# A change to a kernel

A Trainium2 kernel in raw Bass. Each change is traced through the code before it is run; then its result is given, and at the end why.

## The inputs

From the reference program:

~~~python
kernel_name = 'mk_early_fusion_d1_tok_img768_r4_1a9aac'
~~~

The reference program's inputs, by name, type and shape:

~~~text
x: float32 [2, 3, 64, 64]
txt: float32 [2, 128, 192]
L0_tok_W0: float32 [64, 48]
L0_tok_b0: float32 [64]
L0_tok_W1: float32 [64, 192]
L0_tok_b1: float32 [64]
L0_tok_W2: float32 [64, 768]
L0_tok_b2: float32 [64]
L0_tok_Wf: float32 [192, 192]
L0_tok_bf: float32 [192]
L0_tok_idx0: int32 [4096]
L0_tok_idx1: int32 [1024]
L0_tok_idx2: int32 [256]
L0_attn_w_qkv: float32 [192, 576]
L0_attn_b_qkv: float32 [576]
L0_attn_w_out: float32 [192, 192]
L0_attn_b_out: float32 [192]
L0_ffn_w_router: float32 [4, 192]
L0_ffn_gamma1: float32 [192]
L0_ffn_beta1: float32 [192]
L0_ffn_w1: float32 [1344, 192]
L0_ffn_b1: float32 [1344]
L0_ffn_w2: float32 [384, 960]
L0_ffn_b2: float32 [384]
~~~

## The kernel

This version passes the check below. Parts that the changes do not touch are left out, as marked.

~~~python
from contextlib import ExitStack
import numpy as np
import concourse.bass as bass
from concourse import mybir
F32 = mybir.dt.float32
F32R = mybir.dt.float32r
BF16 = mybir.dt.bfloat16
U32 = mybir.dt.uint32
ALU = mybir.AluOpType
ACT = mybir.ActivationFunctionType
AX_X = mybir.AxisListType.X
P = 128
B = 2
IMG = 64
CH = 3
GP = 16
EMBED = 64
D = 192
D2 = D - P
IMG_TOK = 256
TXT_TOK = 128
SEQ = IMG_TOK + TXT_TOK
TOK = B * SEQ
NT = TOK // P
TB = SEQ // P
H = 12
HD = D // H
SLOT = 64
PAIRS = H // 2
HEADS = B * H
GROUP = 4
GROUPS = HEADS // GROUP
STEPS = HEADS // 2
AHEAD = 4
LAST = STEPS + 1
PROBS = 8
VS = 32
UNITS = 2
SCORES = 3
END = STEPS * TB + 3
LATE_SLOT = 1
FILL_SLOT = 5
TURN_SLOT = 26
PROJECT_SLOT = 27
NORM_SLOT = 31
X_SLOT = 32
Y_SLOT = 34
ROUTE_SLOT = 33
ROW_SLOT = 36
LUMPS = ((0, 2), (2, 3))
TURN_BANKS = ((1, 3), (4, 5))
END_BANKS = (4, 5, 6)
ROUTER_BANKS = ((1, 3), (2, 6))
Y_BANKS = ((0, 2), (0, 3))
LOGIT_BANK = (1, 7)
ROW_BANK = (3, 7)
SPREAD_BANKS = ((1, 3), (6, 7))
COUNT_BANK = (6, 4)
COEF_BANKS = ((1, 3), (5, 7))
PICK_BANK = 4
DOWN_BANK = (6, 7, 6, 7, 6, 7)
MLP = 4 * D
MT = MLP // P
E = 4
CAP = SEQ // 2
ORDER = (2, 5, 0, 3, 1, 4)
BLOCKS = [0, 24, 48, 96, 192]
KC = MT + 2
SMALL = 512 + E * P + D + 1
FIRST = (("eye", P), ("qkv_a", 3 * D), ("qkv_b", 3 * D))
LATER = (("interp1", 512), ("pick", 16), ("small", SMALL), ("w1", 2 * EMBED), ("w2", 8 * EMBED), ("w0", B * 96), ("tok_bias", 3),
         ("wf", 3 * D), ("b0", P))
EXPERTS = (("wout_a", D), ("wout_b", D), ("wr_a", E), ("wr_b", E), ("gb_a", 2), ("gb_b", 2), ("fc1_a", MLP), ("fc1_b", MLP))
def columns(parts, name):
    at = 0
    for part, n in parts:
        if part == name:
            return slice(at, at + n)
        at += n
    raise KeyError(name)
def width(parts):
    return sum(n for _, n in parts)
def constants():
# ... lines 84 to 101 left out
    at = 512 + E * P
# ... lines 103 to 106 left out
def ring_uses():
    uses = []
    for slot in range(-AHEAD * TB, END):
        step, i = divmod(slot, TB)
        if step + AHEAD < STEPS:
            uses.append(("S", step + AHEAD, i))
        if maxima_due(step, i) is not None:
            uses.append(("M", maxima_due(step, i)))
        if output_due(step, i) is not None:
            uses.append(("O", output_due(step, i)))
    return uses
def group_due(slot, first):
    g, rest = divmod(slot - first, 2 * TB)
    return g if rest == 0 and 0 <= g < GROUPS - 1 else None
def maxima_due(step, i):
    slot = step * TB + i + 2 * (AHEAD - 2)
    return slot // (2 * TB) if slot % (2 * TB) == 0 and 0 <= slot < GROUPS * 2 * TB else None
# ... lines 124 to 130 left out
def copy_due(step, i):
    slot = step * TB + i
    return GROUPS - 1 if slot == STEPS * TB + 2 else group_due(slot, 2 * TB + 4)
def output_due(step, i):
    slot = step * TB + i
    return GROUPS - 1 if slot == STEPS * TB + 2 else group_due(slot, 4 * TB)
def norm_due(step, i):
    slot = step * TB + i
    return GROUPS - 1 if slot == STEPS * TB + 2 else group_due(slot, 4 * TB + 1)
def turn_order():
    order = [("in", t) for t in range(NT)]
    for b in range(B):
        order += [("A0", b), ("X", b), ("Y", b)]
    return order + [("A1", 0)] + [("end", p) for p in range(TB)]
def early_fusion(nc, rows0, rows1, rows2, index, txt, first, later, experts, halves, second, out):
    uses = ring_uses()
    bank_of = {u: 2 * (n % UNITS) for n, u in enumerate(uses)}
    use_at = {u: n for n, u in enumerate(uses)}
    assert {bank_of["O", g] for g in range(GROUPS - 2, GROUPS)} == set(Y_BANKS[0])
    turn_at = {u: n for n, u in enumerate(turn_order())}
    with ExitStack() as ctx:
        def sb(name, shape, dt=F32):
            return ctx.enter_context(nc.sbuf_tensor(name, shape, dt))
        def sem(name):
            return ctx.enter_context(nc.semaphore(name))
        psum = ctx.enter_context(nc.psum_tensor("psum", [P, 8, 512], F32))
        first_sb = sb("first_sb", [P, width(FIRST)])
        later_sb = sb("later_sb", [P, width(LATER)])
        experts_sb = sb("experts_sb", [P, width(EXPERTS)])
        def of_first(name, rows=P):
            return first_sb[0:rows, columns(FIRST, name)]
        def of_later(name, rows=P):
            return later_sb[0:rows, columns(LATER, name)]
        def of_experts(name, rows=P):
            return experts_sb[0:rows, columns(EXPERTS, name)]
        eye = of_first("eye")
        interp1 = of_later("interp1")
        small_sb = of_later("small")
        interp2 = small_sb[0:32, 0:512]
        eye_bf = sb("eye_bf", [P, P], BF16)
        pick_col = sb("pick_col", [P, 15], BF16)
        spread = sb("spread", [3 * E, E, P], BF16)
        masks = sb("masks", [E, D + 1], BF16)
        ix = sb("ix", [P, 42], U32)
        ix1, ix2, ix0 = ix[:, 0:8], ix[:, 8:10], ix[:, 10:42]
        w0_sb = of_later("w0", EMBED).rearrange("p (b c) -> p b c", b=B)
        w0f = sb("w0f", [96, B, D])
        b0_sb = of_later("b0", EMBED + 1)
        w1_sb = of_later("w1", 96).rearrange("p (j d) -> p j d", j=2)
        w2_sb = of_later("w2", 96).rearrange("p (j d) -> p j d", j=8)
        tok_bias_sb = of_later("tok_bias", EMBED)
        wf_sb = of_later("wf", EMBED + 1).rearrange("p (l d) -> p l d", l=3)
        wqkv_a = of_first("qkv_a")
        wqkv_b = of_first("qkv_b", D2 + 1)
        wout_a = of_experts("wout_a")
        wout_b = of_experts("wout_b", D2 + 1)
        wr_a = of_experts("wr_a")
        wr_b = of_experts("wr_b", D2)
        gb_a = of_experts("gb_a")
        gb_b = of_experts("gb_b", D2)
        fc1_a = of_experts("fc1_a")
        fc1_b = of_experts("fc1_b", D2 + 1)
        fc2_sb = sb("fc2_sb", [P, KC, D])
        gelu = sb("gelu", [P, MT, TOK])
        gat0 = sb("gat0", [P, 32, 6])
        gat1 = sb("gat1", [P, 8, 24])
        gat2 = sb("gat2", [P, 2, 96])
        turned0 = sb("turned0", [96, 2, P])
        own1 = sb("own1", [P, B, 8, 12])
        own2 = sb("own2", [P, B, 2, 48])
        turned1 = sb("turned1", [96, 2, B, 64])
        turned2 = sb("turned2", [96, 8, B, 16])
        level1_t = sb("level1_t", [EMBED, P])
        level2_t = sb("level2_t", [EMBED, 32])
        level1 = sb("level1", [P, D])
        level2 = sb("level2", [32, D])
        fc2_b = gelu[:, 4:MT, :].rearrange("p c n -> p (c n)").rearrange("p (c d) -> p c d", c=KC)
        hid = sb("hid", [P, NT, D])
        xn = sb("xn", [P, NT, D])
# ... lines 210 to 216 left out
        x_a = sb("x_a", [P, TOK])
        x_b = sb("x_b", [D2 + 1, TOK])
# ... lines 219 to 225 left out
        prob = sb("prob", [P, PROBS, TB, SEQ])
# ... lines 227 to 232 left out
        xf_a, xf_b = att_a, att_b
        top = sb("top", [P, NT])
        gate = sb("gate", [P, NT, E])
        gsum = sb("gsum", [P, NT])
        part = sb("part", [P, NT, 3, E], BF16)
        rest = sb("rest", [P, NT, 2, E])
        gate_rows = sb("gate_rows", [3 * E, NT, P], BF16)
        ones_row = sb("ones_row", [E, SEQ])
        beats = prob[:, 2:4].rearrange("p h t n -> p (h t n)").bitcast(BF16).rearrange("p (a n) -> p a n", n=SEQ)
        inside = prob[0:E, 0, 1, :]
        last_rank = sb("last_rank", [E, 1])
        room = sb("room", [E, 1])
        at_edge = prob[0:E, 0, 2, :]
        place = prob[0:E, 1, 0, :]
        chosen = sb("chosen", [E, B, SEQ], BF16)
        weight = sb("weight", [P, NT, E])
        weight_d = xn
        acc = hid
        mlp = y0
        gate_all = gelu[:, 0:E, :].rearrange("p c (b n) -> p b c n", b=B)
        z = y0
        in_idx = sem("in_idx")
        in_tok = sem("in_tok")
        in_txt = sem("in_txt")
        in_qkv = sem("in_qkv")
        in_out = sem("in_out")
        in_fc2 = sem("in_fc2")
        got1 = sem("got1")
        got2 = sem("got2")
        got0 = [sem(f"got0_{part}") for part in range(2)]
        consts_ready = sem("consts_ready")
        v_zeroed = sem("v_zeroed")
        apart = sem("apart")
        folded = sem("folded")
        image_turned = sem("image_turned")
        image_done = sem("image_done")
        image_copied = sem("image_copied")
        v_done = sem("v_done")
# ... lines 271 to 282 left out
        pe_turn = sem("pe_turn")
# ... lines 284 to 328 left out
        def tile_count(layer, pair, i, a):
            return (layer * STEPS + pair) * 2 * TB + 2 * i + a + 1
        def slot_count(layer, pair, i):
            return (layer * STEPS + pair) * TB + i + 1
        def v_bank(layer, t):
            if layer == 0 and t == NT - 1:
                return 3
            return 2 + layer * (t % 2)
        def qk_bank(layer, t):
            return 4 if layer == 0 and t == NT - 1 else t % 2
        @block.sync
        def _(sp):
            sp.dma_start(ix[:], index).then_inc(in_idx, 16)
            sp.dma_start(hid[:, TB - 1:NT:TB, :], txt.rearrange("p (b d) -> p b d", b=B)).then_inc(in_txt, 16)
            sp.dma_start(first_sb[:], first).then_inc(in_qkv, 16)
            sp.dma_start(later_sb[:], later).then_inc(in_tok, 16)
            sp.wait_ge(got0[0], GP * 16)
            sp.dma_start(experts_sb[:], experts).then_inc(in_out, 16)
            for half, dst in enumerate((fc2_sb, fc2_b)):
                sp.dma_start(dst[:], halves[half].rearrange("p (c d) -> p c d", c=KC)).then_inc(in_fc2, 16)
            sp.wait_ge(qkv_done, NT)
            sp.dma_start(first_sb[:, columns(FIRST, "qkv_a").start:columns(FIRST, "qkv_b").stop], second).then_inc(in_qkv, 16)
            for layer in range(2):
                for g in range(GROUPS):
                    sp.wait_ge(rows_ready, layer * GROUPS + g + 1)
                    for n in range(0, GROUP, 2):
                        b, h = divmod(g * GROUP + n, H)
                        sp.dma_start(q_t[3 * HD:SLOT + 3 * HD + 1:SLOT, h // 2, b * SEQ:(b + 1) * SEQ].bitcast(F32),
                                     max_row[n:n + 2, g % 2, :].bitcast(F32)).then_inc(rows_in[layer][g], 16)
            for n in range(2 + TB):
                b = n // 2 if n < 2 else 1
                low, high = LUMPS[n] if b == 0 else (n - 2, n - 1)
                sp.wait_ge(z_ready, n + 1)
                sp.dma_start(out[b, low * P:high * P, :].rearrange("(t p) d -> p t d", p=P),
                             z[:, b * TB + low:b * TB + high, :]).then_inc(stored, 16)
            sp.wait_ge(stored, 16 * (2 + TB))
        @block.gpsimd
        def _(pool):
            pool.memset(x_b[D2:D2 + 1, :], 1.0).then_inc(ones_ready, 1)
            pool.wait_ge(ones_ready, 1)
            pool.memset(att_b[D2:D2 + 1, :], 1.0).then_inc(ones_ready, 1)
            pool.wait_ge(ones_ready, 2)
            pool.wait_ge(in_idx, 16)
            def gather(dst, rows, index, done):
                nc.gpsimd.indirect_dma_start(
                    out=dst, out_offset=None, in_=rows,
                    in_offset=bass.IndirectOffsetOnAxis(ap=index, axis=0)).then_inc(done, 16)
            def root(n, tiles, norms=1):
                pool.wait_ge(mv_ready, n + 1)
                pool.tensor_tensor(rstd[:, 0:norms, tiles], var_eps[:, 0:norms, tiles], half[:, 0:norms, tiles],
                                   ALU.pow).then_inc(rstd_ready, 1)
            for j in range(8):
                gather(gat1[:, j, :], rows1, ix1[:, j:j + 1], got1)
                if j == 1:
                    root(0, slice(2, NT, TB))
            for j in range(2):
                gather(gat2[:, j, :], rows2, ix2[:, j:j + 1], got2)
            for j in range(32):
                gather(gat0[:, j, :], rows0, ix0[:, j:j + 1], got0[j // GP])
            root(2, slice(1, NT, TB))
            for b in range(B):
                root(3 + b, slice(b * TB, (b + 1) * TB), 2)
            pool.wait_ge(weight_ready, 1)
            for t in range(NT):
                pool.wait_ge(mlp_copied, t + 1)
                pool.tensor_tensor(mlp[:, t, :], mlp[:, t, :], weight_d[:, t, :], ALU.mult).then_inc(mlp_weighted, 1)
                pool.wait_ge(mlp_weighted, t + 1)
                pool.tensor_tensor(acc[:, t, :], acc[:, t, :], mlp[:, t, :], ALU.add).then_inc(mlp_added, 1)
        @block.tensor
        def _(pe):
            mm = nc.tensor.matmul
            def fold_pixels():
                pe.wait_ge(in_tok, 16)
                pe.wait_ge(turned, 2)
                for b in range(B):
                    last = mm(psum[0:96, 4, b * D:(b + 1) * D], w0_sb[:, b, :], wf_sb[0:EMBED, 0, :], start=True, stop=True)
                last.then_inc(folded, 1)
            def coarse_levels():
                for done, n in ((high_ready, 4), (low_ready, 2)):
                    pe.wait_ge(done, n)
                pe.wait_ge(apart, 2)
                for b in range(B):
                    nc.tensor.transpose(psum[0:96, 0, b * P:(b + 1) * P], own1[:, b].rearrange("p j c -> p (j c)"), eye)
                for b in range(B):
                    last = nc.tensor.transpose(psum[0:96, 1, b * P:(b + 1) * P], own2[:, b].rearrange("p j c -> p (j c)"), eye)
                last.then_inc(pe_tok, 1)
                pe.wait_ge(ev_tok, 1)
                for jh in range(2):
                    mm(psum[0:EMBED, 2, 0:P], w1_sb[:, jh, :], turned1[:, jh].rearrange("p b g -> p (b g)"),
                       start=jh == 0, stop=jh == 1)
                pe.wait_ge(ev_level, 1)
                for jh in range(8):
                    last = mm(psum[0:EMBED, 4, 0:32], w2_sb[:, jh, :], turned2[:, jh].rearrange("p b g -> p (b g)"),
                              start=jh == 0, stop=jh == 7)
                last.then_inc(pe_tok, 1)
                pe.wait_ge(ev_level, 3)
                mm(psum[:, 0, 0:D], level1_t[:], wf_sb[0:EMBED, 1, :], start=True, stop=True)
                mm(psum[0:32, 1, 0:D], level2_t[:], wf_sb[0:EMBED, 2, :], start=True, stop=True).then_inc(pe_tok, 1)
                pe.wait_ge(ev_tok, 2)
                pe.wait_ge(ev_level, 4)
            def image_base(gt):
                if gt:
                    pe.wait_ge(image_copied, gt)
                mm(psum[:, 3, 0:B * D], b0_sb[:], wf_sb[:, 0:1, :].to_broadcast([EMBED + 1, B, D]), start=True, stop=False)
                for b in range(B):
                    tok = slice((2 * b + gt) * P, (2 * b + gt + 1) * P)
                    at = psum[:, 3, b * D:(b + 1) * D]
                    mm(at, interp1[:, tok], level1[:], start=False, stop=False)
                    mm(at, interp2[:, tok], level2[:], start=False, stop=False)
            def turn_image(gt):
                if gt:
                    pe.wait_ge(turned, 2 + 2 * gt)
                    for n in range(8):
                        keep_clock(4)
                pe.wait_ge(got0[gt], GP * 16)
                nc.tensor.transpose(psum[0:96, 4, 0:P], gat0[:, GP * gt:GP * (gt + 1), :].rearrange("p j c -> p (j c)"),
                                    eye).then_inc(image_turned, 1)
            def image_pixels(gt):
                pe.wait_ge(ev_level, 5 + gt)
                mm(psum[:, 3, 0:B * D], turned0[:, gt, :], w0f[:], start=False, stop=True).then_inc(image_done, 1)
            def turn(src, t, bank, done):
                nc.tensor.transpose(psum[:, bank, 0:P], src[:, t, 0:P], eye)
                nc.tensor.transpose(psum[0:D2, bank, P:2 * P], src[:, t, P:D], eye).then_inc(done, 1)
            def stack_copied(n, u):
                if u == 1:
                    pe.wait_ge(stack_ready_v, n + 1)
                else:
                    pe.wait_ge(stack_ready, 2 * n + (u > 0) + 1)
# ... lines 457 to 467 left out
            def stacks(layer, t):
                pe.wait_ge(high_ready, 2 * (layer * NT + t + 1))
                pe.wait_ge(low_ready, layer * NT + t + 1)
                for u in range(3):
                    stack(layer, t, u)
            def turn_input(t):
                pe.wait_ge(xn_ready, t + 1)
                if t >= 1:
                    pe.wait_ge(turned, t)
                if t >= 4:
                    pe.wait_ge(ev_level, 6)
                turn(xn, ORDER[t], 4, pe_turn)
            def project_tile(layer, t):
                project_values(layer, t)
                project_keys(layer, t)
            def project_values(layer, t):
                n = layer * NT + t
                if layer == 0:
                    pe.wait_ge(turned, t + 1)
                else:
                    pe.wait_ge(hin_ready, t // TB + 1)
                    if t == 0:
                        pe.wait_ge(turned, turn_at["Y", 1] + 1)
                tile = ORDER[t] if layer == 0 else t
                tok = slice(tile * P, (tile + 1) * P)
                if n == NT - 1:
                    pe.wait_ge(image_copied, 2)
                elif n >= 1:
                    pe.wait_ge(v_copied, n - layer)
                bank = v_bank(layer, t)
                mm(psum[:, bank, 0:D], x_a[:, tok], wqkv_a[:, 2 * D:3 * D], start=True, stop=False)
                mm(psum[:, bank, 0:D], x_b[:, tok], wqkv_b[:, 2 * D:3 * D], start=False, stop=True).then_inc(v_done, 1)
            def project_keys(layer, t):
                n = layer * NT + t
                tile = ORDER[t] if layer == 0 else t
                tok = slice(tile * P, (tile + 1) * P)
                if t >= 2:
                    pe.wait_ge(high_ready, 2 * (n - 1))
                    pe.wait_ge(low_ready, n - 1)
                bank = qk_bank(layer, t)
                mm(psum[:, bank, 0:2 * D], x_a[:, tok], wqkv_a[:, 0:2 * D], start=True, stop=False)
                mm(psum[:, bank, 0:2 * D], x_b[:, tok], wqkv_b[:, 0:2 * D], start=False, stop=True).then_inc(qkv_done, 1)
            def project_text():
                turn_input(0)
                turn_input(1)
                project_tile(0, 0)
                project_tile(0, 1)
                fold_pixels()
            def project_images():
                turn_input(2)
                turn_input(3)
                project_tile(0, 2)
                project_tile(0, 3)
                image_base(1)
                stacks(0, 2)
                turn_image(1)
                stacks(0, 3)
                image_pixels(1)
                for n in range(5):
                    keep_clock(4)
                turn_input(4)
                turn_input(5)
                project_tile(0, 4)
                project_tile(0, 5)
                stacks(0, 4)
            def project_experts():
# ... lines 534 to 538 left out
                stacks(1, NT - 1)
            def keep_clock(bank):
                mm(psum[:, bank, 0:256], eye, later_sb[:, 0:256], start=True, stop=True)
            def feed_forward_down(t, chunks):
                pe.wait_ge(gelu_ready, (t // TB + 1) * MT)
                if t == 0:
# ... lines 545 to 552 left out
            def turn_lump(src, b, banks):
                for p in range(TB):
                    t = b * TB + p
                    nc.tensor.transpose(psum[:, banks[0], p * P:(p + 1) * P], src[:, t, 0:P], eye)
                    last = nc.tensor.transpose(psum[0:D2, banks[1], p * P:(p + 1) * P], src[:, t, P:D], eye)
                last.then_inc(pe_turn, 1)
            def turn_router(b):
                pe.wait_ge(xn_ready, NT + (b + 1) * TB)
                turn_lump(xn, b, ROUTER_BANKS[b])
            def turn_expert(b):
                pe.wait_ge(y_ready, (b + 1) * TB)
                turn_lump(y0, b, Y_BANKS[b])
# ... lines 565 to 587 left out
            def count(b, n):
                pe.wait_ge(beats_ready, b * E * TB + n + 1)
                e = n // TB
                mm(psum[0:E, COUNT_BANK[b], 0:SEQ], pick_col[:, 7 - e:7 - e + E], beats[:, n, :],
                   start=n == 0, stop=n == E * TB - 1).then_inc(counted, 1)
# ... lines 593 to 678 left out
                def turn_end(p):
                    pe.wait_ge(norm_ready, 2 * GROUPS + p)
                    t = TB + p
                    nc.tensor.transpose(psum[:, END_BANKS[p], 0:P], att[:, t, 0:P], eye)
                    nc.tensor.transpose(psum[0:D2, END_BANKS[p], P:2 * P], att[:, t, P:D], eye).then_inc(pe_turn, 1)
                def project_end(p):
                    pe.wait_ge(turned, turn_at["end", p] + 1)
                    tok = slice((TB + p) * P, (TB + p + 1) * P)
                    mm(psum[:, p, 0:D], att_a[:, tok], fc2_sb[:, MT, :], start=True, stop=False)
                    mm(psum[:, p, 0:D], att_b[:, tok], fc2_sb[0:D2 + 1, MT + 1, :], start=False, stop=True).then_inc(fc2_done, 1)
# ... lines 689 to 769 left out
                    spread_gate(0, 2)
                    spread_gate(0, 3)
                    for n in range(E * TB):
                        count(0, n)
                for lump in range(2):
                    project_output(1, lump)
            pe.wait_ge(in_qkv, 16)
            pe.wait_ge(ones_ready, 2)
            project_text()
            coarse_levels()
            image_base(0)
            turn_image(0)
            image_pixels(0)
            stacks(0, 0)
            stacks(0, 1)
            project_images()
            pe.wait_ge(in_out, 16)
            attention(0)
            pe.wait_ge(gate_all_ready, E)
# ... lines 789 to 817 left out
                feed_forward_down(t, range(MT))
            coefficients(1)
            feed_forward_down(TB - 1, range(MT))
            project_experts()
            attention(1)
        @block.scalar
        def _(act):
            def copy_folded():
                act.wait_ge(folded, 1)
                act.activation(w0f[:], psum[0:96, 4, 0:B * D].rearrange("p (b d) -> p b d", b=B), ACT.Copy)
            def coarse_levels():
                act.wait_ge(pe_tok, 1)
                act.activation(turned2[:], psum[0:96, 1, 0:B * P].rearrange("p (b j g) -> p j b g", b=B, j=8),
                               ACT.Copy).then_inc(ev_level, 1)
                act.wait_ge(pe_tok, 2)
                act.activation(level1_t[:], psum[0:EMBED, 2, 0:P], ACT.Identity, bias=tok_bias_sb[:, 1:2]).then_inc(ev_level, 1)
                act.activation(level2_t[:], psum[0:EMBED, 4, 0:32], ACT.Identity, bias=tok_bias_sb[:, 2:3]).then_inc(ev_level, 1)
                act.wait_ge(pe_tok, 3)
                act.activation(level2[:], psum[0:32, 1, 0:D], ACT.Copy).then_inc(ev_level, 1)
            def spread_of_image():
                act.wait_ge(mv_ready, 2)
                act.activation(std[:], var_eps[:, 0, 0:NT:TB], ACT.Sqrt).then_inc(std_ready, 1)
            def turned_image(gt):
                act.wait_ge(image_turned, gt + 1)
                act.activation(turned0[:, gt, :], psum[0:96, 4, 0:P], ACT.Copy).then_inc(ev_level, 1)
            def copy_turned(kind, t, bank, dst_a, dst_b):
                tile = ORDER[t] if kind == "in" else t
                tok = slice(tile * P, (tile + 1) * P)
                act.wait_ge(pe_turn, turn_at[kind, t] + 1)
                act.activation(dst_a[:, tok], psum[:, bank, 0:P], ACT.Copy)
                act.activation(dst_b[0:D2, tok], psum[0:D2, bank, P:2 * P], ACT.Copy).then_inc(turned, 1)
            def copy_lump(kind, b):
                banks = (ROUTER_BANKS if kind == "X" else TURN_BANKS)[b]
                tok = slice(b * SEQ, (b + 1) * SEQ)
                act.wait_ge(pe_turn, turn_at[kind, b] + 1)
                act.activation(att_a[:, tok], psum[:, banks[0], 0:SEQ], ACT.Copy)
                act.activation(att_b[0:D2, tok], psum[0:D2, banks[1], 0:SEQ], ACT.Copy).then_inc(turned, 1)
            def copy_expert_input(b):
                tok = slice(b * SEQ, (b + 1) * SEQ)
                act.wait_ge(pe_turn, turn_at["Y", b] + 1)
                act.activation(x_a[:, tok], psum[:, Y_BANKS[b][0], 0:SEQ], ACT.Identity, scale=gb_a[:, 0:1], bias=gb_a[:, 1:2])
                act.activation(x_b[0:D2, tok], psum[0:D2, Y_BANKS[b][1], 0:SEQ], ACT.Identity,
                               scale=gb_b[:, 0:1], bias=gb_b[:, 1:2]).then_inc(turned, 1)
            def exp_logits(b):
                act.wait_ge(logits_in, b + 1)
                g = gate[:, b * TB:(b + 1) * TB]
                act.activation(g, g, ACT.Exp).then_inc(exp4_ready, 1)
            def copy_gate_rows(b):
                act.wait_ge(parts_psum, b + 1)
                act.activation(gate_rows[:, b * TB:(b + 1) * TB],
                               psum[0:3 * E, ROW_BANK[b], 0:TB * P // 2].bitcast(BF16).rearrange("p (t b) -> p t b", b=P),
                               ACT.Copy).then_inc(gate_rows_ready, 1)
            def copy_gate_all(b, e):
                act.wait_ge(spread_done, b * E + e + 1)
                act.activation(gate_all[:, b, e, :], psum[:, SPREAD_BANKS[b][e % 2], 0:SEQ], ACT.Copy).then_inc(gate_all_ready, 1)
            def gelus(b, f):
                n = b * MT + f
                act.wait_ge(fc1_done, n + 1)
                act.activation(gelu[:, f, b * SEQ:(b + 1) * SEQ], psum[:, 4 + n % 2, 0:SEQ], ACT.Gelu).then_inc(gelu_ready, 1)
            def copy_stack(layer, t, u):
                tile = ORDER[t] if layer == 0 else t
                act.wait_ge(stack_psum, 3 * (layer * NT + t) + u + 1)
                pair = 0 if u == 0 else 2
                act.activation((q_t if u == 0 else k_t)[:, pair:pair + 4, tile * P:(tile + 1) * P],
                               psum[:, 5 + u, :].rearrange("p (a b) -> p a b", b=P), ACT.Copy).then_inc(stack_ready, 1)
            def copy_middle_stack(t):
                tile = ORDER[t]
# ... lines 885 to 889 left out
            def stacks(layer, t):
                for u in (0, 2):
                    copy_stack(layer, t, u)
# ... lines 893 to 897 left out
                if n >= 2:
                    act.wait_ge(stack_psum, 3 * (n - 1))
                src = psum[:, qk_bank(layer, t), 0:2 * D].rearrange("p (s h d) -> p s h d", s=2, h=H)
                for s, nat, slots in ((0, nat_q, (0, 2)), (1, nat_k, (0, 1))):
                    dst = nat[:, t % 2].bitcast(F32R)
                    for slot in slots:
                        last = act.activation(dst[:, :, slot * HD:(slot + 1) * HD], src[:, s], ACT.Copy)
                    last.then_inc(high_ready, 1)
            def copy_input(t):
                copy_turned("in", t, 4, x_a, x_b)
            def project_text():
                copy_input(0)
                copy_input(1)
                high_parts(0, 0)
                high_parts(0, 1)
                copy_folded()
            def project_images():
                copy_input(2)
                copy_input(3)
                high_parts(0, 2)
                high_parts(0, 3)
                stacks(0, 2)
                turned_image(1)
                stacks(0, 3)
                copy_input(4)
                copy_input(5)
                high_parts(0, 4)
                high_parts(0, 5)
                stacks(0, 4)
            def copy_down(t):
                act.wait_ge(mlp_done, t + 1)
                act.activation(mlp[:, t, :], psum[:, DOWN_BANK[t], 0:D], ACT.Copy).then_inc(mlp_copied, 1)
            def project_experts():
                stacks(1, 0)
# ... lines 932 to 1020 left out
        def _(dve):
            chain = [0]
            def link(instruction):
                chain[0] += 1
                instruction.then_inc(dve_done, 1)
                dve.wait_ge(dve_done, chain[0])
            dve.memset(half[:], -0.5)
            dve.memset(ones_row[:], 1.0)
            def add_halves():
                dve.wait_ge(in_fc2, 32)
                link(dve.tensor_tensor(fc2_sb[:], fc2_sb[:], fc2_b[:], ALU.add))
            def image_norm(gt):
                tiles = range(gt, NT, TB)
                dve.wait_ge(image_done, gt + 1)
                for b in range(B):
                    last = dve.bn_stats(stats[:, TB * b + gt, :], psum[:, 3, b * D:(b + 1) * D])
                link(last)
                settle(tiles)
                dve.tensor_copy(hid[:, gt:NT:TB, :], psum[:, 3, 0:B * D].rearrange("p (b d) -> p b d", b=B)).then_inc(image_copied, 1)
                dve.wait_ge(image_copied, gt + 1)
                if gt == 0:
                    middle_stack(0, 0)
                    root_of_image()
                normalised(gt, hid, xn, xn_ready, tiles)
# ... lines 1045 to 1052 left out
            def settle(tiles, norms=1):
# ... lines 1054 to 1057 left out
                if norms == 2:
                    dve.tensor_scalar(var_eps[:, 1, span], mv[:, span, 1], 1.0 + 1e-6, 1e-5 * 1e-6, ALU.mult, ALU.add)
                dve.tensor_scalar(var_eps[:, 0, span], mv[:, span, 1], 1e-5, None, ALU.add).then_inc(mv_ready, 1)
            def moments(src, tiles, norms=1):
                for t in tiles:
                    last = dve.bn_stats(stats[:, t, :], src[:, t, :])
                link(last)
                settle(tiles, norms)
            def normalised(n, src, dst, ready, tiles, norm=0):
                dve.wait_ge(rstd_ready, n + 1)
                for t in tiles:
                    dve.tensor_scalar(dst[:, t, :], src[:, t, :], mv[:, t, 0:1], rstd[:, norm, t:t + 1],
                                      ALU.subtract, ALU.mult).then_inc(ready, 1)
            def of_lump(b, lump):
                first, end = LUMPS[lump]
                return (slice(b * TB + first, b * TB + end),
                        psum[:, TURN_BANKS[b][lump], 0:(end - first) * D].rearrange("p (t d) -> p t d", d=D))
            def add_residual(b, lump):
                tiles, projected = of_lump(b, lump)
                dve.wait_ge(proj_done, 2 * b + lump + 1)
                dve.tensor_tensor(hid[:, tiles, :], projected, hid[:, tiles, :], ALU.add).then_inc(hid_ready, 1)
            def moments_of_sum(b):
                dve.wait_ge(hid_ready, 2 * (b + 1))
                moments(hid, range(b * TB, (b + 1) * TB), 2)
            def both_norms(b):
                tiles = range(b * TB, (b + 1) * TB)
                normalised(2 + b, hid, xn, xn_ready, tiles)
                normalised(2 + b, hid, y0, y_ready, tiles, 1)
            def add_normalised(b):
                tiles = slice(b * TB, (b + 1) * TB)
                dve.wait_ge(y_ready, (b + 1) * TB)
                dve.tensor_tensor(acc[:, tiles], hid[:, tiles], xn[:, tiles], ALU.add).then_inc(sum_ready, 1)
            def form_output(b, lump):
                tiles, projected = of_lump(b, lump)
                dve.wait_ge(fc2_done, 2 * b + lump + 1)
                link(dve.tensor_tensor(z[:, tiles, :], projected, weight_d[:, tiles, :], ALU.mult))
                dve.tensor_tensor(z[:, tiles, :], z[:, tiles, :], acc[:, tiles, :], ALU.add).then_inc(z_ready, 1)
# ... lines 1095 to 1102 left out
            def low_parts(layer, t):
                n = layer * NT + t
                dve.wait_ge(v_done, n + 1)
                v = psum[:, v_bank(layer, t), 0:D].rearrange("p (h d) -> p h d", d=HD)
                dve.tensor_copy(v_sb[:, ORDER[t] if layer == 0 else t, :, 0:HD], v).then_inc(v_copied, 1)
                dve.wait_ge(high_ready, 2 * (n + 1))
                bank = psum[:, qk_bank(layer, t), 0:2 * D].rearrange("p (s h d) -> p s h d", s=2, h=H)
                dve.tensor_tensor(nat_q[:, t % 2, :, HD:2 * HD].bitcast(F32R), bank[:, 0], nat_q[:, t % 2, :, 0:HD], ALU.subtract)
                dve.tensor_tensor(nat_k[:, t % 2, :, 2 * HD:3 * HD].bitcast(F32R), bank[:, 1], nat_k[:, t % 2, :, 0:HD],
                                  ALU.subtract).then_inc(low_ready, 1)
# ... lines 1113 to 1135 left out
            def attention(layer):
                def normalise(g):
# ... lines 1138 to 1143 left out
                    if layer == 1 and g == GROUPS - 1:
                        for p in range(TB):
                            dve.tensor_tensor(att[:, TB + p, h0 * HD:(h0 + GROUP) * HD].rearrange("p (h d) -> p h d", h=GROUP),
                                              o[:, p, :, 0:HD],
                                              den[:, g % 2, p].rearrange("p (h o) -> p h o", o=1).to_broadcast([P, GROUP, HD]),
                                              ALU.mult).then_inc(norm_ready, 1)
                        return
                    dst = att[:, TB * b:TB * (b + 1), h0 * HD:(h0 + GROUP) * HD].rearrange("p q (h d) -> p q h d", h=GROUP)
                    dve.tensor_tensor(dst, o[:, :, :, 0:HD],
                                      den[:, g % 2].rearrange("p q (h o) -> p q h o", o=1).to_broadcast([P, TB, GROUP, HD]),
                                      ALU.mult).then_inc(norm_ready, 1)
                for slot in range(-AHEAD * TB, END):
                    step, i = divmod(slot, TB)
                    pair = step + AHEAD
                    if pair < STEPS:
# ... lines 1159 to 1163 left out
                        dve.tensor_reduce(neg_max[:, g % 3, i, 2 * half_of:2 * half_of + 2],
                                          psum[:, bank:bank + 2, 0:SEQ],
                                          AX_X, ALU.max, negate=True).then_inc(max_ready, 1)
                    if layer == 0 and slot == ROUTE_SLOT:
                        softmax(0)
# ... lines 1169 to 1175 left out
                        if layer == 0:
                            moments_of_sum(0)
                    if layer == 0 and slot == NORM_SLOT:
                        both_norms(0)
                        add_normalised(0)
            dve.memset(nat_q[:], 0.0)
            dve.memset(nat_k[:], 1.0).then_inc(consts_ready, 1)
            dve.wait_ge(in_txt, 16)
            moments(hid, range(2, NT, TB))
            normalised(0, hid, xn, xn_ready, range(2, NT, TB))
            dve.memset(v_sb[:], 0.0).then_inc(v_zeroed, 1)
            dve.wait_ge(v_zeroed, 1)
            dve.memset(v_sb[:, :, :, HD:HD + 1], 1.0)
            low_parts(0, 0)
            low_parts(0, 1)
            dve.wait_ge(got1, 8 * 16)
            dve.tensor_copy(own1[:], gat1[:].rearrange("p j (b c) -> p b j c", b=B)).then_inc(apart, 1)
            dve.wait_ge(got2, 2 * 16)
            dve.tensor_copy(own2[:], gat2[:].rearrange("p j (b c) -> p b j c", b=B)).then_inc(apart, 1)
            dve.wait_ge(pe_tok, 1)
            dve.tensor_copy(turned1[:], psum[0:96, 0, 0:B * P].rearrange("p (b j g) -> p j b g", b=B, j=2)).then_inc(ev_tok, 1)
            dve.wait_ge(pe_tok, 3)
            dve.tensor_copy(level1[:], psum[:, 0, 0:D]).then_inc(ev_tok, 1)
            dve.tensor_copy(eye_bf[:], eye)
            dve.tensor_copy(pick_col[:], of_later("pick")[:, 0:15])
            dve.tensor_copy(masks[:], small_sb[0:E, 512 + E * P:SMALL])
            link(dve.tensor_copy(spread[:], small_sb[0:3 * E, 512:512 + E * P].rearrange("p (e n) -> p e n", e=E)))
            image_norm(0)
# ... lines 1204 to 1276 left out
            for p in range(TB):
                t = TB + p
                dve.wait_ge(fc2_done, 2 + p + 1)
                link(dve.tensor_tensor(z[:, t, :], psum[:, p, 0:D], weight_d[:, t, :], ALU.mult))
                dve.tensor_tensor(z[:, t, :], z[:, t, :], acc[:, t, :], ALU.add).then_inc(z_ready, 1)
def kernel(x, txt, L0_tok_W0, L0_tok_b0, L0_tok_W1, L0_tok_b1, L0_tok_W2, L0_tok_b2, L0_tok_Wf, L0_tok_bf,
           L0_tok_idx0, L0_tok_idx1, L0_tok_idx2, L0_attn_w_qkv, L0_attn_b_qkv, L0_attn_w_out, L0_attn_b_out,
# ... lines 1284 to 1287 left out
    x = a["x"]
    def patches(p):
        h = IMG // p
        t = x.reshape(B, CH, h, p, h, p).transpose(2, 4, 0, 3, 5, 1)
        return t.reshape(h * h, B * p * p * CH)
    def index(name, shape, order):
        i = a[name].view(np.uint32)
        return i.reshape(shape).transpose(order)
# ... lines 1296 to 1303 left out
    bias = lambda w, b: np.concatenate([w, b[None, :]], axis=0)
    def pack(parts, given):
        rows = np.zeros((P, width(parts)), np.float32)
        for name, _ in parts:
            part = given[name].reshape(given[name].shape[0], -1)
            rows[:part.shape[0], columns(parts, name)] = part
        return rows
    wqkv = bias(a["L0_attn_w_qkv"], a["L0_attn_b_qkv"])
    wout = bias(a["L0_attn_w_out"], a["L0_attn_b_out"])
    wr = a["L0_ffn_w_router"].T
    gb = np.stack([a["L0_ffn_gamma1"], a["L0_ffn_beta1"]], axis=1)
    fc1 = bias(a["L0_ffn_w1"].T, a["L0_ffn_b1"])
    fc2 = np.zeros((KC * P, 2 * D), np.float32)
    fc2[:MLP + D + 1] = bias(a["L0_ffn_w2"].T, a["L0_ffn_b2"])
    arrays = {
        "rows0": patches(1), "rows1": patches(2), "rows2": patches(4),
        "index": np.concatenate([index("L0_tok_idx1", (64, 2, 8), (1, 0, 2)).reshape(P, 8),
                                 index("L0_tok_idx2", (16, 8, 2), (1, 0, 2)).reshape(P, 2),
                                 index("L0_tok_idx0", (2, P, GP), (1, 0, 2)).reshape(P, 32)], axis=1),
        "txt": a["txt"].transpose(1, 0, 2).reshape(P, B * D),
        "first": pack(FIRST, {"eye": wide[:, :P], "qkv_a": wqkv[:P], "qkv_b": wqkv[P:]}),
        "later": pack(LATER, {
            "interp1": wide[:, P:P + 512], "pick": wide[:, P + 512:], "small": small,
            "w1": a["L0_tok_W1"].T.reshape(2, 96, EMBED).transpose(1, 0, 2),
            "w2": a["L0_tok_W2"].T.reshape(8, 96, EMBED).transpose(1, 0, 2),
            "w0": w0,
            "tok_bias": np.stack([a["L0_tok_b0"], a["L0_tok_b1"], a["L0_tok_b2"]], axis=1),
            "wf": wf,
            "b0": np.concatenate([np.repeat(a["L0_tok_b0"][:, None], P, axis=1), np.ones((1, P), np.float32)])}),
        "experts": pack(EXPERTS, {"wout_a": wout[:P], "wout_b": wout[P:], "wr_a": wr[:P], "wr_b": wr[P:],
# ... lines 1334 to 1339 left out
    args = [nc.dram_tensor(k, v.shape, mybir.dt.from_np(v.dtype), kind="ExternalInput").ap() for k, v in arrays.items()]
    out = nc.dram_tensor("out", (B, SEQ, D), F32, kind="ExternalOutput").ap()
# ... lines 1342 to 1345 left out
~~~

## The check

Each version is built for the chip and then run in the instruction-level simulator with its race detector on. The run must end, and the outputs must be finite and agree with the reference within bounds. A version can fail by a data race, a semaphore race, a deadlock, NaN or inf, wrong values, a read of memory that it has not written, or a refusal by the build. The simulator fills memory that was never written with NaN and refuses most reads of bytes that still belong to an earlier tile.

## Change 1, to the kernel above

~~~diff
--- before.py
+++ after.py
@@ -70,6 +70,12 @@
 FIRST = (("eye", P), ("qkv_a", 3 * D), ("qkv_b", 3 * D))
 LATER = (("interp1", 512), ("pick", 16), ("small", SMALL), ("w1", 2 * EMBED), ("w2", 8 * EMBED), ("w0", B * 96), ("tok_bias", 3),
          ("wf", 3 * D), ("b0", P))
+BLOCKS_1, CHUNKS_1, WIDE_1 = 8, 8, 24
+BLOCKS_2, CHUNKS_2, WIDE_2 = 2, 2, 96
+COARSE_IDX = (BLOCKS_1 + BLOCKS_2) * P
+COARSE = (("idx", COARSE_IDX), ("rows1", CHUNKS_1 * WIDE_1), ("rows2", CHUNKS_2 * WIDE_2), ("own", 1), ("start", CHUNKS_1))
+TEXT_BANK = 3
+HOT_BANK = 4
 EXPERTS = (("wout_a", D), ("wout_b", D), ("wr_a", E), ("wr_b", E), ("gb_a", 2), ("gb_b", 2), ("fc1_a", MLP), ("fc1_b", MLP))
 def columns(parts, name):
     at = 0
@@ -142,7 +148,7 @@
     for b in range(B):
         order += [("A0", b), ("X", b), ("Y", b)]
     return order + [("A1", 0)] + [("end", p) for p in range(TB)]
-def early_fusion(nc, rows0, rows1, rows2, index, txt, first, later, experts, halves, second, out):
+def early_fusion(nc, rows0, index, txt, coarse, first, later, experts, halves, second, out):
     uses = ring_uses()
     bank_of = {u: 2 * (n % UNITS) for n, u in enumerate(uses)}
     use_at = {u: n for n, u in enumerate(uses)}
@@ -172,7 +178,7 @@
         spread = sb("spread", [3 * E, E, P], BF16)
         masks = sb("masks", [E, D + 1], BF16)
         ix = sb("ix", [P, 42], U32)
-        ix1, ix2, ix0 = ix[:, 0:8], ix[:, 8:10], ix[:, 10:42]
+        ix0 = ix[:, 10:42]
         w0_sb = of_later("w0", EMBED).rearrange("p (b c) -> p b c", b=B)
         w0f = sb("w0f", [96, B, D])
         b0_sb = of_later("b0", EMBED + 1)
@@ -193,8 +199,9 @@
         fc2_sb = sb("fc2_sb", [P, KC, D])
         gelu = sb("gelu", [P, MT, TOK])
         gat0 = sb("gat0", [P, 32, 6])
-        gat1 = sb("gat1", [P, 8, 24])
-        gat2 = sb("gat2", [P, 2, 96])
+        chunk_of = sb("chunk_of", [P, BLOCKS_1 + BLOCKS_2], U32)
+        in_chunk1 = sb("in_chunk1", [P, BLOCKS_1, CHUNKS_1])
+        in_chunk2 = sb("in_chunk2", [P, BLOCKS_2, CHUNKS_2])
         turned0 = sb("turned0", [96, 2, P])
         own1 = sb("own1", [P, B, 8, 12])
         own2 = sb("own2", [P, B, 2, 48])
@@ -239,6 +246,17 @@
         gate_rows = sb("gate_rows", [3 * E, NT, P], BF16)
         ones_row = sb("ones_row", [E, SEQ])
         beats = prob[:, 2:4].rearrange("p h t n -> p (h t n)").bitcast(BF16).rearrange("p (a n) -> p a n", n=SEQ)
+        early = prob[:].rearrange("p h t n -> p (h t n)")
+        at = width(COARSE)
+        coarse_sb = early[:, 0:at]
+        place_of = early[:, at:at + COARSE_IDX].bitcast(U32)
+        hot = early[:, at + COARSE_IDX:at + 2 * COARSE_IDX]
+        at += 2 * COARSE_IDX
+        kept1 = early[:, at:at + BLOCKS_1 * CHUNKS_1 * WIDE_1].rearrange("p (j c e) -> p j c e", j=BLOCKS_1, c=CHUNKS_1)
+        at += BLOCKS_1 * CHUNKS_1 * WIDE_1
+        kept2 = early[:, at:at + BLOCKS_2 * CHUNKS_2 * WIDE_2].rearrange("p (j c e) -> p j c e", j=BLOCKS_2, c=CHUNKS_2)
+        def of_coarse(name):
+            return coarse_sb[:, columns(COARSE, name)]
         inside = prob[0:E, 0, 1, :]
         last_rank = sb("last_rank", [E, 1])
         room = sb("room", [E, 1])
@@ -257,8 +275,9 @@
         in_qkv = sem("in_qkv")
         in_out = sem("in_out")
         in_fc2 = sem("in_fc2")
-        got1 = sem("got1")
-        got2 = sem("got2")
+        in_coarse = sem("in_coarse")
+        hot_ready = sem("hot_ready")
+        hot_done = sem("hot_done")
         got0 = [sem(f"got0_{part}") for part in range(2)]
         consts_ready = sem("consts_ready")
         v_zeroed = sem("v_zeroed")
@@ -341,6 +360,7 @@
             sp.dma_start(ix[:], index).then_inc(in_idx, 16)
             sp.dma_start(hid[:, TB - 1:NT:TB, :], txt.rearrange("p (b d) -> p b d", b=B)).then_inc(in_txt, 16)
             sp.dma_start(first_sb[:], first).then_inc(in_qkv, 16)
+            sp.dma_start(coarse_sb, coarse).then_inc(in_coarse, 16)
             sp.dma_start(later_sb[:], later).then_inc(in_tok, 16)
             sp.wait_ge(got0[0], GP * 16)
             sp.dma_start(experts_sb[:], experts).then_inc(in_out, 16)
@@ -377,14 +397,10 @@
                 pool.wait_ge(mv_ready, n + 1)
                 pool.tensor_tensor(rstd[:, 0:norms, tiles], var_eps[:, 0:norms, tiles], half[:, 0:norms, tiles],
                                    ALU.pow).then_inc(rstd_ready, 1)
-            for j in range(8):
-                gather(gat1[:, j, :], rows1, ix1[:, j:j + 1], got1)
+            for j in range(32):
+                gather(gat0[:, j, :], rows0, ix0[:, j:j + 1], got0[j // GP])
                 if j == 1:
                     root(0, slice(2, NT, TB))
-            for j in range(2):
-                gather(gat2[:, j, :], rows2, ix2[:, j:j + 1], got2)
-            for j in range(32):
-                gather(gat0[:, j, :], rows0, ix0[:, j:j + 1], got0[j // GP])
             root(2, slice(1, NT, TB))
             for b in range(B):
                 root(3 + b, slice(b * TB, (b + 1) * TB), 2)
@@ -401,11 +417,30 @@
                 pe.wait_ge(in_tok, 16)
                 pe.wait_ge(turned, 2)
                 for b in range(B):
-                    last = mm(psum[0:96, 4, b * D:(b + 1) * D], w0_sb[:, b, :], wf_sb[0:EMBED, 0, :], start=True, stop=True)
+                    last = mm(psum[0:96, TEXT_BANK, b * D:(b + 1) * D], w0_sb[:, b, :], wf_sb[0:EMBED, 0, :],
+                              start=True, stop=True)
                 last.then_inc(folded, 1)
+            def pick_rows():
+                pe.wait_ge(in_coarse, 16)
+                pe.wait_ge(hot_ready, 1)
+                for j in range(BLOCKS_1):
+                    at = (j % 2) * CHUNKS_1 * WIDE_1
+                    last = mm(psum[:, HOT_BANK + j // 2, at:at + CHUNKS_1 * WIDE_1], hot[:, j * P:(j + 1) * P],
+                              of_coarse("rows1"), start=True, stop=True)
+                    if j in (BLOCKS_1 // 2 - 1, BLOCKS_1 - 1):
+                        last.then_inc(hot_done, 1)
+                for j in range(BLOCKS_2):
+                    for c in range(CHUNKS_2):
+                        at = 2 * CHUNKS_1 * WIDE_1
+                        last = mm(psum[:, HOT_BANK + j * CHUNKS_2 + c, at:at + WIDE_2],
+                                  hot[:, (BLOCKS_1 + j) * P:(BLOCKS_1 + j + 1) * P],
+                                  of_coarse("rows2")[:, c * WIDE_2:(c + 1) * WIDE_2], start=True, stop=True)
+                last.then_inc(hot_done, 1)
             def coarse_levels():
                 for done, n in ((high_ready, 4), (low_ready, 2)):
                     pe.wait_ge(done, n)
+                for n in range(7):
+                    keep_clock(2)
                 pe.wait_ge(apart, 2)
                 for b in range(B):
                     nc.tensor.transpose(psum[0:96, 0, b * P:(b + 1) * P], own1[:, b].rearrange("p j c -> p (j c)"), eye)
@@ -476,7 +511,7 @@
                     pe.wait_ge(turned, t)
                 if t >= 4:
                     pe.wait_ge(ev_level, 6)
-                turn(xn, ORDER[t], 4, pe_turn)
+                turn(xn, ORDER[t], TEXT_BANK if t < 2 else 4, pe_turn)
             def project_tile(layer, t):
                 project_values(layer, t)
                 project_keys(layer, t)
@@ -512,7 +547,6 @@
                 turn_input(1)
                 project_tile(0, 0)
                 project_tile(0, 1)
-                fold_pixels()
             def project_images():
                 turn_input(2)
                 turn_input(3)
@@ -776,6 +810,8 @@
             pe.wait_ge(in_qkv, 16)
             pe.wait_ge(ones_ready, 2)
             project_text()
+            pick_rows()
+            fold_pixels()
             coarse_levels()
             image_base(0)
             turn_image(0)
@@ -824,7 +860,7 @@
         def _(act):
             def copy_folded():
                 act.wait_ge(folded, 1)
-                act.activation(w0f[:], psum[0:96, 4, 0:B * D].rearrange("p (b d) -> p b d", b=B), ACT.Copy)
+                act.activation(w0f[:], psum[0:96, TEXT_BANK, 0:B * D].rearrange("p (b d) -> p b d", b=B), ACT.Copy)
             def coarse_levels():
                 act.wait_ge(pe_tok, 1)
                 act.activation(turned2[:], psum[0:96, 1, 0:B * P].rearrange("p (b j g) -> p j b g", b=B, j=8),
@@ -904,7 +940,7 @@
                         last = act.activation(dst[:, :, slot * HD:(slot + 1) * HD], src[:, s], ACT.Copy)
                     last.then_inc(high_ready, 1)
             def copy_input(t):
-                copy_turned("in", t, 4, x_a, x_b)
+                copy_turned("in", t, TEXT_BANK if t < 2 else 4, x_a, x_b)
             def project_text():
                 copy_input(0)
                 copy_input(1)
@@ -1029,6 +1065,43 @@
             def add_halves():
                 dve.wait_ge(in_fc2, 32)
                 link(dve.tensor_tensor(fc2_sb[:], fc2_sb[:], fc2_b[:], ALU.add))
+            def find_chunks():
+                dve.wait_ge(in_idx, 16)
+                link(dve.tensor_scalar(chunk_of[:], ix[:, 0:BLOCKS_1 + BLOCKS_2], P * (CHUNKS_1 - 1), None, ALU.bitwise_and))
+            def one_hots():
+                dve.wait_ge(in_coarse, 16)
+                link(dve.tensor_scalar(place_of, of_coarse("idx").bitcast(U32), P - 1, None, ALU.bitwise_and))
+                dve.tensor_scalar(hot, place_of, of_coarse("own"), None, ALU.is_equal).then_inc(hot_ready, 1)
+                at = 0
+                for dst, blocks, chunks in ((in_chunk1, BLOCKS_1, CHUNKS_1), (in_chunk2, BLOCKS_2, CHUNKS_2)):
+                    last = dve.tensor_tensor(
+                        dst[:], chunk_of[:, at:at + blocks].rearrange("p (j o) -> p j o", o=1).to_broadcast([P, blocks, chunks]),
+                        of_coarse("start")[:, 0:chunks].rearrange("p (o c) -> p o c", o=1).to_broadcast([P, blocks, chunks]),
+                        ALU.is_equal)
+                    at += blocks
+                link(last)
+            def keep_chunks():
+                for bank in range(BLOCKS_1 // 2):
+                    if bank % 2 == 0:
+                        dve.wait_ge(hot_done, bank // 2 + 1)
+                    j = slice(2 * bank, 2 * bank + 2)
+                    last = dve.tensor_tensor(
+                        kept1[:, j], psum[:, HOT_BANK + bank, 0:2 * CHUNKS_1 * WIDE_1]
+                        .rearrange("p (j c e) -> p j c e", j=2, c=CHUNKS_1),
+                        in_chunk1[:, j].rearrange("p j (c o) -> p j c o", o=1).to_broadcast([P, 2, CHUNKS_1, WIDE_1]), ALU.mult)
+                link(last)
+                for b in range(B):
+                    last = dve.tensor_reduce(own1[:, b], kept1[:, :, :, b * 12:(b + 1) * 12].rearrange("p j c e -> p j e c"),
+                                             AX_X, ALU.add)
+                last.then_inc(apart, 1)
+                dve.wait_ge(hot_done, 3)
+                at = 2 * CHUNKS_1 * WIDE_1
+                link(dve.tensor_tensor(
+                    kept2.rearrange("p j c e -> p (j c) e"), psum[:, HOT_BANK:HOT_BANK + 4, at:at + WIDE_2],
+                    in_chunk2[:].rearrange("p j (c o) -> p (j c) o", o=1).to_broadcast([P, 4, WIDE_2]), ALU.mult))
+                dve.tensor_tensor(own2[:].rearrange("p b j e -> p j b e"),
+                                  kept2[:, :, 0].rearrange("p j (b e) -> p j b e", b=B),
+                                  kept2[:, :, 1].rearrange("p j (b e) -> p j b e", b=B), ALU.add).then_inc(apart, 1)
             def image_norm(gt):
                 tiles = range(gt, NT, TB)
                 dve.wait_ge(image_done, gt + 1)
@@ -1182,16 +1255,15 @@
             dve.memset(nat_k[:], 1.0).then_inc(consts_ready, 1)
             dve.wait_ge(in_txt, 16)
             moments(hid, range(2, NT, TB))
+            find_chunks()
             normalised(0, hid, xn, xn_ready, range(2, NT, TB))
             dve.memset(v_sb[:], 0.0).then_inc(v_zeroed, 1)
             dve.wait_ge(v_zeroed, 1)
             dve.memset(v_sb[:, :, :, HD:HD + 1], 1.0)
+            one_hots()
             low_parts(0, 0)
             low_parts(0, 1)
-            dve.wait_ge(got1, 8 * 16)
-            dve.tensor_copy(own1[:], gat1[:].rearrange("p j (b c) -> p b j c", b=B)).then_inc(apart, 1)
-            dve.wait_ge(got2, 2 * 16)
-            dve.tensor_copy(own2[:], gat2[:].rearrange("p j (b c) -> p b j c", b=B)).then_inc(apart, 1)
+            keep_chunks()
             dve.wait_ge(pe_tok, 1)
             dve.tensor_copy(turned1[:], psum[0:96, 0, 0:B * P].rearrange("p (b j g) -> p j b g", b=B, j=2)).then_inc(ev_tok, 1)
             dve.wait_ge(pe_tok, 3)
@@ -1315,12 +1387,20 @@
     fc1 = bias(a["L0_ffn_w1"].T, a["L0_ffn_b1"])
     fc2 = np.zeros((KC * P, 2 * D), np.float32)
     fc2[:MLP + D + 1] = bias(a["L0_ffn_w2"].T, a["L0_ffn_b2"])
+    def chunks(rows, n):
+        return rows.reshape(n, P, -1).transpose(1, 0, 2).reshape(P, -1)
+    blocks = np.concatenate([index("L0_tok_idx1", (64, 2, 8), (2, 1, 0)).reshape(-1),
+                             index("L0_tok_idx2", (16, 8, 2), (2, 1, 0)).reshape(-1)])
     arrays = {
-        "rows0": patches(1), "rows1": patches(2), "rows2": patches(4),
+        "rows0": patches(1),
         "index": np.concatenate([index("L0_tok_idx1", (64, 2, 8), (1, 0, 2)).reshape(P, 8),
                                  index("L0_tok_idx2", (16, 8, 2), (1, 0, 2)).reshape(P, 2),
                                  index("L0_tok_idx0", (2, P, GP), (1, 0, 2)).reshape(P, 32)], axis=1),
         "txt": a["txt"].transpose(1, 0, 2).reshape(P, B * D),
+        "coarse": pack(COARSE, {"idx": np.repeat(blocks.view(np.float32)[None, :], P, axis=0),
+                                "rows1": chunks(patches(2), CHUNKS_1), "rows2": chunks(patches(4), CHUNKS_2),
+                                "own": np.arange(P, dtype=np.float32)[:, None],
+                                "start": np.repeat(P * np.arange(CHUNKS_1, dtype=np.float32)[None, :], P, axis=0)}),
         "first": pack(FIRST, {"eye": wide[:, :P], "qkv_a": wqkv[:P], "qkv_b": wqkv[P:]}),
         "later": pack(LATER, {
             "interp1": wide[:, P:P + 512], "pick": wide[:, P + 512:], "small": small,
~~~

### Trace

1. The diff, hunk by hunk.
 - Constants: `COARSE` (1280+192+192+1+8 = 1673 columns), `TEXT_BANK = 3`, `HOT_BANK = 4`.
 - Signature: `rows1`, `rows2` go and `coarse` comes. `ix1`, `ix2`, `gat1`, `gat2` go; `chunk_of`, `in_chunk1`, `in_chunk2` come.
 - `early` views over `prob`: `coarse_sb`, `place_of`, `hot`, `kept1`, `kept2`.
 - Semaphores `got1`, `got2` are replaced by `in_coarse`, `hot_ready`, `hot_done`.
 - SP: one more load. Pool: ten gathers removed, `root(0)` moved into the `gat0` loop.
 - PE: `fold_pixels` in bank 3, new `pick_rows` in banks 4 to 7, seven `keep_clock(2)`, first two `turn_input` in bank 3, and `fold_pixels` after `pick_rows`.
 - ACT: `copy_folded` and `copy_input` follow the bank.
 - DVE: `find_chunks`, `one_hots`, `keep_chunks` replace the two copies.
 - Host: `chunks`, `blocks` and the packed `coarse` array.

2. Host layout and arguments. `patches(2)` has 32·32 = 1024 rows of 2·12 = 24, which is 8 chunks of 128. `patches(4)` has 256 rows of 96, which is 2 chunks. `blocks` with order (2,1,0) gives flat j·128 + a·64 + g, matching the old partition a·64 + g and column j; idx2 gives j·128 + a·16 + g likewise. The dictionary order rows0, index, txt, coarse, first, later, experts matches the new signature. The layout is right.

3. Do the views fit in `prob`? It has 8·3·384 = 9216 floats per partition. The ends are 1673, 1673+1280 = 2953 (`place_of`), 4233 (`hot`), 4233+1536 = 5769 (`kept1`), 5769+384 = 6153 (`kept2`). They are disjoint and inside. SBUF shrinks: 1536 bytes go, 40+256+16 come.

4. Are the values right? `hot` compares the index & 127 with `own` = partition, so block j is a one-hot stationary operand and `pick_rows` yields row `place` of every chunk. `chunk_of` masks with 128·7 = 896 and is compared with `start` = 128·c. The reduce over c, or the sum of the two kept chunks, leaves the selected row. In `keep_chunks`, `own1[:, b]` is [P,8,12] and the reduce input is [P,8,12,8]; `own2` as p j b e is [P,2,2,48] and matches. The AND runs uint32 to uint32; the Trainium skill's scalar operand page says raw-bit mode keeps bits exact and takes a raw immediate. How the builder encodes the integer 127 is not visible. Shapes and arithmetic agree.

5. Who writes before the first read? `find_chunks` waits `in_idx`; `one_hots` waits `in_coarse`, links `place_of`, then writes all 1280 columns of `hot` before `hot_ready`. `in_chunk1` and `in_chunk2` are linked. PSUM columns 0:384 and 384:480 of banks 4 to 7 are all written before their `hot_done` thresholds 1, 2, 3. The later use of `prob` by attention comes after PE's `apart` wait and PE's scores. No unwritten read appears.

6. Is there a cycle? PE `project_values(0,1)` waits `v_copied` 1, which comes from DVE `low_parts(0,0)`, after `one_hots`, which waits only for DMA and earlier DVE work. PE `pick_rows` waits `hot_ready` 1, already issued before `low_parts`. ACT's `high_parts` needs `qkv_done`, met before `pick_rows`; `copy_folded` then needs `folded`. DVE `keep_chunks` needs `hot_done`. Pool's `root(0)` waits `mv_ready` 1, with no dependence on gathers. Nothing waits in a ring.

7. Bank 3 reuse. `turn_input(1)` waits `turned` 1, and `fold_pixels` waits `turned` 2, so ACT has finished reading the transposes. Does `image_base(0)` overwrite the fold before `copy_folded` reads it? It has no wait of its own for gt = 0, but PE's `coarse_levels` ends on `pe.wait_ge(ev_level, 4)`, incremented by ACT instructions queued after `copy_folded`; the Trainium skill states ScalarE is strict FIFO. That closes it.

8. Bank 2 for `keep_clock(2)`: it follows `low_ready` 2, which comes after both v copies out of bank 2. `later_sb` is loaded, since `fold_pixels` waited `in_tok`. Closed.

9. Banks 4 to 7 after `pick_rows`: the next writers are `coarse_levels` (bank 4), `turn_image(0)` (bank 4) and the stacks (5 to 7). All come after `pe.wait_ge(apart, 2)`, whose second increment follows the linked `kept2` read of PSUM. Closed for later users.

10. Inside `pick_rows` itself, against `keep_chunks`. Trips: j=0 writes bank 4 columns 0:192; j=3 writes bank 5 columns 192:384 and raises `hot_done` to 1; j=4 to 7 fill banks 6 and 7, raising it to 2. Then the second loop writes columns 384:480 of bank 4 (j=0,c=0), 5, 6 and 7, and raises it to 3.
 DVE: bank index 0 waits `hot_done` 1 and reads bank 4 columns 0:384; index 1 reads bank 5; index 2 waits `hot_done` 2 and reads bank 6; index 3 reads bank 7. Only afterwards comes `dve.wait_ge(hot_done, 3)`.
 Is the `rows2` matmul into bank 4 ordered against the DVE read of bank 4? PE has no wait between `last.then_inc(hot_done, 1)` of j=3 and the second loop. `apart` is waited for only in `coarse_levels`. DVE's threshold for bank 4 is 1, and for banks 6 and 7 it is 2, both below 3. So neither side waits for the other.
 The bytes are disjoint (0:384 against 384:480), but the bank and all four quadrants are the same. The Trainium skill's PSUM page says a TensorE write and a VectorE read in one bank and quadrant collide even at disjoint columns, and asks for semaphores by bank.

11. Could other waits order it by accident? DVE reaches `keep_chunks` after `low_parts(0,1)`, which waits `high_ready` 4 from ACT, which needs only `qkv_done` 2 from `project_keys(0,1)`, before `pick_rows`. This may make DVE late, but it does not order it after the `rows2` matmuls. The pair is unordered on all four banks.

12. Weighing. Layout, values, initialisation, bank 3 and the wait graph close. The one open place is PE's `rows2` writes into banks 4 to 7 while DVE may read the `rows1` products in them. A detector that works by bank reports it; one that works by bytes, or only by simulated overlap, could let it through, since DVE probably arrives late. The forecast is a PSUM bank conflict between `pick_rows` and `keep_chunks`, with a real chance of a pass.

Verdict before the run: it fails with a data race (chance of passing: 35 in 100).

### Result

The version failed with a data race.

~~~text
PsumBankConflict: PSUM bank conflict (core 0): DVE READ(psum) and the earlier PE WRITE(psum) both use PSUM bank 4, partitions 0-31, and nothing orders them: the earlier instruction is PE instruction #21 and engine DVE is only synchronized with PE instructions through #16.
Prior Instruction I-278 :  PE Matmult out=[dt.float32@psum_set+2432:[[4096, 128], [1, 96]]] in=[dt.float32@prob_set+1472:[[9216, 128], [1, 96]], dt.float32@prob_set+3977:[[9216, 128], [1, 128]]] start_tensor_calc=True stop_tensor_calc=True tile_size=(128, 128) tile_position=(0, 0) 
Current Instruction I-2472 : DVE TensorTensor wait:S[hot_done]>=1 out=[dt.float32@prob_set+4233:[[9216, 128], [1, 384]]] in=[dt.float32@psum_set+2048:[[4096, 128], [1, 384]], dt.float32@in_chunk1_set:[[64, 128], [1, 16], [0, 24]]] op=AluOpType.mult 
~~~

## Trying a fix

Step 10 found it. The DVE read I-2472, waiting for `hot_done` 1, meets PE instruction #21, the first `rows2` matmul into bank 4 (offset 2432 = 2048 + 384), while DVE knows PE only through #16. Waiting for 3 covers banks 4 to 7.

~~~diff
--- before.py
+++ after.py
@@ -1082,7 +1082,6 @@
                 link(last)
             def keep_chunks():
+                dve.wait_ge(hot_done, 3)
                 for bank in range(BLOCKS_1 // 2):
-                    if bank % 2 == 0:
-                        dve.wait_ge(hot_done, bank // 2 + 1)
                     j = slice(2 * bank, 2 * bank + 2)
                     last = dve.tensor_tensor(
~~~

The third `hot_done` increment sits on the last `rows2` matmul, so every PE write of `pick_rows` precedes the first DVE read. Later PE writers to these banks wait for `apart` 2. No cycle arises: `pick_rows` needs only `hot_ready` and `in_coarse`, both met before `keep_chunks`. Counts and space stay unchanged. The remaining risk is a fault hidden until now, such as the encoding of the integer masks or a left-out user of `prob`. Chance of passing: 87 in 100.

The patched version passed the check.

The run confirms that with all `hot_done` increments awaited the conflict is gone and no other fault is reported; the version was not run on a chip. The patch cures the fault but over-orders: bank 4 reads now also wait for banks 6 and 7, which gives up that overlap. The later wait for 3 is redundant. Issuing the second loop of `pick_rows` first could also order the pair, but its increment would then be the first, so the DVE waits for 1 and 2 would have to become 2 and 3; this is not run. "needs only" omits PE's earlier wait for `v_copied`, met by `low_parts(0, 0)`.

## Why change 1 failed

The Trainium skill's PSUM page gives the rule: PE and DVE accesses to one bank and quadrant must be ordered, even at disjoint columns. Before the change, DVE copied `gat1` and `gat2` from SBUF after `got1` and `got2`, so no PSUM bank was shared there. By that page, overlapping accesses on a chip would raise `PSUM_COLLISION` and give the reader mostly wrong data; whether they would overlap is not run.

The trace in hindsight. Step 10 decided the case, and it holds. Step 11's reading, that `low_parts(0,1)` gives no order against the `rows2` matmuls, is borne out too. The doubt in step 12 is settled: for a PE write and a DVE read in one PSUM bank and quadrant, the checker reports by bank and ordering, not by bytes.

The patched version supports the layout, AND mask and wait graph of steps 2 to 9 within the check. Step 5's word on attention, step 6's and step 11's `qkv_done`, and step 7's place of ACT's `coarse_levels` after `copy_folded` rest on left-out lines. The run named no second fault.

To carry over. When a change packs two matmul products into one PSUM bank and quadrant at disjoint columns, check that the semaphore count releasing a VectorE or ScalarE read of either product comes after every matmul write still to come in that bank before PE next waits for the reader.
